# A change to a kernel

A Trainium2 kernel in raw Bass. Each change is traced through the code before it is run; then its result is given, and at the end why.

## The inputs

From the reference program:

~~~python
kernel_name = 'mk_adaln_d1_jaxref_r4_10b095'
~~~

The reference program's inputs, by name, type and shape:

~~~text
L0_attn_x: float32 [8, 1024, 512]
L0_attn_w_q: float32 [512, 512]
L0_attn_b_q: float32 [512]
L0_attn_w_k: float32 [512, 512]
L0_attn_b_k: float32 [512]
L0_attn_w_v: float32 [512, 512]
L0_attn_b_v: float32 [512]
L0_attn_w_o: float32 [512, 512]
L0_attn_b_o: float32 [512]
L0_ffn_gate_w: float32 [32, 512]
L0_ffn_bias_corr: float32 [32]
L0_ffn_up_w: float32 [32, 256, 512]
L0_ffn_down_w: float32 [32, 512, 256]
L0_ffn_shared_up_w: float32 [1024, 512]
L0_ffn_shared_down_w: float32 [512, 1024]
L0_c: float32 [8, 512]
L0_wmod: float32 [512, 3072]
~~~

## The kernel

This version passes the check below. Parts that the changes do not touch are left out, as marked.

~~~python
import numpy as np
import concourse.bass as bass
from concourse import mybir
from contextlib import ExitStack
FP32 = mybir.dt.float32
F32R = mybir.dt.float32r
BF16 = mybir.dt.bfloat16
I32 = mybir.dt.int32
U32 = mybir.dt.uint32
ALU = mybir.AluOpType
ACT = mybir.ActivationFunctionType
AX = mybir.AxisListType
P = 128
NB, S, D = 8, 1024, 512
T = NB * S
DK = D // P
HD = 32
NG = D // P
GH = P // HD
UNIT = 512
UT = UNIT // P
HALVES = S // UNIT
NE, NGR, EPG = 32, 8, 4
TOPG, TOPK = 4, 4
HID, HS, CAP = 256, 1024, 256
ROUTE_SCALE = 2.5
# ... lines 27 to 31 left out
def raw(ap):
    return ap.bitcast(FP32)
class Chain:
    def __init__(self, eng, sem, base):
        self.eng, self.sem, self.base, self.n = eng, sem, base, 0
# ... lines 37 to 39 left out
    def wait(self):
        self.sem.wait(self.eng, self.base + self.n)
class Sem:
    def __init__(self, sem, credit):
        self.sem, self.credit = sem, credit
    def wait(self, eng, value):
        low = value if isinstance(value, int) else value.min_val
        if isinstance(value, int) and value <= 0:
            return
        assert isinstance(value, int) or low + self.credit > 0, (self.sem, low)
        eng.wait_ge(self.sem, value + self.credit)
def hold(eng, sem, value, mark):
    sem.wait(eng, value)
    eng.sem_inc(mark.sem, 1)
# ... lines 54 to 56 left out
    def sb(self, name, shape, dt):
        return self.ctx.enter_context(self.nc.sbuf_tensor(self.prefix + name, shape, dt))
    def ps(self, name, shape=(P, 512), dt=FP32):
        return self.ctx.enter_context(self.nc.psum_tensor(self.prefix + name, list(shape), dt))
    def sem(self, name, credit=None):
        sem = Sem(self.ctx.enter_context(self.nc.semaphore(self.prefix + name)),
                  self.credit if credit is None else credit)
        self.all.append(sem)
        return sem
    def sems(self, name, n, credit=None):
        return [self.sem(f"{name}{i}", credit) for i in range(n)]
    def give_credit(self, eng):
        for sem in self.all:
# ... lines 70 to 178 left out
def stage_qkv(nc, x, wqkvT, bqk, bv, mod_dram, qk_dram, v_dram):
    with ExitStack() as ctx:
        s = Scope(nc, ctx, "qkv_")
        x_sb = [s.sb(f"x{p}", [P, UT, D], FP32) for p in range(2)]
        wraw = s.sb("wraw", [P, DK, D], FP32)
        w_hi = [s.sb(f"w_hi{j}", [P, DK, D], F32R) for j in range(3)]
        w_lo = [s.sb(f"w_lo{j}", [P, DK, D], F32R) for j in range(3)]
        hT_hi = [s.sb(f"hT_hi{p}", [P, DK, UNIT], F32R) for p in range(2)]
        hT_lo = [s.sb(f"hT_lo{p}", [P, DK, UNIT], F32R) for p in range(2)]
# ... lines 188 to 190 left out
        ident = s.sb("ident", [P, P], FP32)
# ... lines 192 to 196 left out
        RING, BANKS = 4, 6
# ... lines 198 to 200 left out
        ps_t = [s.ps(f"ps_t{n}") for n in range(2)]
        ps_m = [s.ps(f"ps_m{n}") for n in range(BANKS)]
        w_loaded, w_hi_done, w_lo_done = s.sem("w_loaded"), s.sem("w_hi_done"), s.sem("w_lo_done")
        consts, pool_own, dve_own = s.sem("consts"), s.sem("pool_own"), s.sem("dve_own")
        x_in, mod_in = s.sems("x_in", 2), s.sem("mod_in")
        var_done, std_done, norm_done, h_done = s.sem("var"), s.sem("std"), s.sem("norm"), s.sem("h")
        mul_done = s.sem("mul")
        tr_done, hi_done, lo_done = s.sem("tr"), s.sem("hi"), s.sem("lo")
# ... lines 209 to 213 left out
        LAST = NB - 1
# ... lines 215 to 221 left out
        def _(sp):
            s.give_credit(sp)
            def load_x(b, half):
                src = x[bass.ds(b, 1), half * UNIT:(half + 1) * UNIT, :]
                sp.dma_start(x_sb[half][:, :, :], src.rearrange("o (t p) d -> p (o t) d", p=P)).then_inc(x_in[half].sem, 16)
            def load_mod(b):
                for m, j in enumerate((M_SA, M_CA)):
                    sp.dma_start(mod[:, m, :], mod_dram[bass.ds(b, 1), j, :].broadcast_to([P, D])).then_inc(mod_in.sem, 16)
# ... lines 230 to 238 left out
            def body(b, half, more):
                u = b * HALVES + half
                if more or half == 0:
                    if not isinstance(b, int) or b < LAST:
                        tr_done.wait(sp, DK * (u + 1))
                        load_x(b + 1, half)
                        if half == 0:
                            h_done.wait(sp, UT * (u + 2))
                            load_mod(b + 1)
                for n in range(NQK):
                    elo_done.wait(sp, NQK * u + n + 1)
                    which, g = (QHI, n) if n < NG else (KHI, n - NG)
                    for part, tile in ((0, out_hi), (1, out_lo)):
                        dst = qk_dram[which + part, bass.ds(b * NG + g, 1), :, half * UNIT:(half + 1) * UNIT]
                        sp.dma_start(dst.rearrange("o p t -> (o p) t"), raw(tile[n % RING][:, :])).then_inc(qk_out[n % RING].sem, 16)
                for t in range(UT):
                    ev_done.wait(sp, UT * u + t + 1)
                    tok = half * UNIT + t * P
                    dst = v_dram[bass.ds(b * NG, NG), tok:tok + P, :]
                    sp.dma_start(dst.rearrange("g t j -> t g j"),
                                 out_v[t][:, :].rearrange("p (g j) -> p g j", g=NG)).then_inc(v_out[t].sem, 16)
# ... lines 260 to 266 left out
        def _(pool):
# ... lines 268 to 277 left out
            def body(b, half, more):
                if more:
                    u = b * HALVES + half
                    modulate(u + 1, 1 - half, b + half)
            steps(pool, body)
        @block.scalar
        def _(act):
# ... lines 285 to 292 left out
            def body(b, half, more):
                u = b * HALVES + half
                mm_done.wait(act, NM * (u - 1))
                for k in range(DK):
                    tr_done.wait(act, DK * u + k + 1)
                    act.activation(hT_hi[half][:, k, :], ps_t[k % 2][:, :], ACT.Copy).then_inc(hi_done.sem, 1)
                if more:
                    root(u + 1)
                for n in range(NQK):
                    mm_done.wait(act, NM * u + n + 1)
                    use = (NQK // RING) * u + n // RING
                    qk_out[n % RING].wait(act, 32 * use)
                    act.activation(out_hi[n % RING][:, :], ps_m[n % BANKS][:, :], ACT.Identity,
                                   bias=bqk_sb[:, n:n + 1]).then_inc(ehi_done.sem, 1)
            steps(act, body)
        @block.vector
        def _(dve):
# ... lines 310 to 330 left out
            def body(b, half, more):
                u = b * HALVES + half
                for k in range(DK):
                    hi_done.wait(dve, DK * u + k + 1)
                    dve.tensor_tensor(hT_lo[half][:, k, :], ps_t[k % 2][:, :], raw(hT_hi[half][:, k, :]),
                                      ALU.subtract).then_inc(lo_done.sem, 1)
                if more:
                    layernorm(u + 1, 1 - half, b + half)
                for n in range(NQK):
                    ehi_done.wait(dve, NQK * u + n + 1)
                    dve.scalar_tensor_tensor(out_lo[n % RING][:, :], ps_m[n % BANKS][:, :], bqk_sb[:, n:n + 1],
                                             raw(out_hi[n % RING][:, :]), op0=ALU.add, op1=ALU.subtract).then_inc(elo_done.sem, 1)
                for t in range(UT):
                    mm_done.wait(dve, NM * u + NQK + t + 1)
                    v_out[t].wait(dve, 16 * u)
                    dve.tensor_tensor(out_v[t][:, :], ps_m[(NQK + t) % BANKS][:, :], bv_sb[:, :], ALU.add).then_inc(ev_done.sem, 1)
            steps(dve, body)
        @block.tensor
        def _(pe):
            pool_own.wait(pe, 2)
            def body(b, half, more):
# ... lines 352 to 381 left out
def stage_attention(nc, qk_dram, v_dram, o_dram):
# ... lines 383 to 389 left out
    with ExitStack() as ctx:
# ... lines 391 to 403 left out
        ones = s.sb("ones", [P, HD], FP32)
        ident = s.sb("ident", [P, P], FP32)
# ... lines 406 to 412 left out
        pool_own, consts, ln_done, rec_done, mark = (s.sem(n) for n in ("pool_own", "consts", "ln", "rec", "mark"))
# ... lines 414 to 421 left out
        HT = UNIT // P
# ... lines 423 to 440 left out
        def steps(step):
            LOOPS = (GROUPS - 3) // SLOT - 1
            def run(eng):
                first = Group(0, 0, 0)
# ... lines 445 to 459 left out
        def _(sp):
            s.give_credit(sp)
            def load(G):
                for tile, parts in ((qs, (QHI, QHI, QLO)), (ks, (KHI, KLO, KHI))):
                    for r, part in enumerate(parts):
                        src = qk_dram[part, bass.ds(G.g, 1), :, :].rearrange("o (h d) t -> d (o h) t", d=HD)
                        sp.dma_start(raw(tile[G.slot][r * HD:(r + 1) * HD, :, :]), src).then_inc(q_in[G.slot].sem, 16)
                src = v_dram[bass.ds(G.g, 1), :, :].rearrange("o (k p) j -> p (o k) j", p=P)
# ... lines 468 to 497 left out
        def _(pool):
# ... lines 499 to 536 left out
        def _(act):
            act.preload_act_table_set("natural_log_exp_and_others")
            def take(group, qh, c):
                pv_done.wait(act, NC * group.g + c + 1)
                olo_done.wait(act, QH * group.g + qh - 1)
                act.activation(total_sb[qh][:, :], ps_sum[:, :], ACT.Copy).then_inc(t_free.sem, 1)
# ... lines 543 to 572 left out
        def _(dve):
# ... lines 574 to 577 left out
            def step(cur, prev):
# ... lines 579 to 584 left out
                def negate():
# ... lines 586 to 591 left out
                    dve.scalar_tensor_tensor(m_lo[:, :], top, -1.0, raw(m_hi[:, :]),
                                             op0=ALU.mult, op1=ALU.subtract).then_inc(mlo_done.sem, 1)
# ... lines 594 to 609 left out
        def _(pe):
            consts.wait(pe, 1)
            def step(cur, prev):
                def scores(lo, hi):
                    for i in range(lo, hi):
# ... lines 615 to 618 left out
                        top, bank = (t + 1) * P, ps_s[i % 2]
# ... lines 620 to 623 left out
                        pe.matmul(bank[:, t * P:top], ident16[:, :], mask_q[:, :], start=False, stop=True).then_inc(s_done.sem, 1)
# ... lines 625 to 637 left out
                def total(group, c):
# ... lines 639 to 641 left out
                    accumulate(c, ps_sum, lambda h: ones[:, :]).then_inc(pv_done.sem, 1)
                def turn():
                    max_done.wait(pe, N1 * (cur.g + 1))
                    pe.transpose(ps_s[0][0:GH * KT, 0:P], rowmax[:, :], ident[:, :]).then_inc(mt_done.sem, 1)
# ... lines 646 to 673 left out
                        if group and h == 2:
                            total(group, (c - 1) % NC)
                if not cur:
                    weigh(prev, NC - 1)
                    total(prev, NC - 1)
# ... lines 679 to 697 stand in the diff
        bo_sb = s.sb("bo", [P, D], FP32)
        bias_sb = s.sb("bias", [P, NE], FP32)
        ident = s.sb("ident", [P, P], FP32)
        before = s.sb("before", [P, P], BF16)
        ones = s.sb("ones", [P, P], BF16)
        stats, tmp = s.sb("stats", [P, UT, 6], FP32), s.sb("tmp", [P, UT, 3], FP32)
        mv, std, rstd = s.sb("mv", [P, UT, 2], FP32), s.sb("std", [P, UT], FP32), s.sb("rstd", [P, UT], FP32)
        UG = UT * NGR
        score, biased = s.sb("score", [P, UT, NE], FP32), s.sb("biased", [P, UT, NE], FP32)
        masked = s.sb("masked", [P, UT, NE], FP32)
# ... lines 708 to 711 left out
        chosen = s.sb("chosen", [P, UG], I32)
        top, top_idx = s.sb("top", [P, UT, 8], FP32), s.sb("top_idx", [P, UT, 8], U32)
        expert = s.sb("expert", [P, UT, TOPK], FP32)
        iota_i, iota = s.sb("iota_i", [P, NE], I32), s.sb("iota", [P, NE], FP32)
        onehot, picked = s.sb("onehot", [P, UT, TOPK, NE], FP32), s.sb("picked", [P, UT, TOPK, NE], FP32)
        weight, den = s.sb("weight", [P, UT, TOPK], FP32), s.sb("den", [P, UT], FP32)
        sel, sel_acc = s.sb("sel", [P, UT, NE], BF16), s.sb("sel_acc", [P, NE], BF16)
        sel_sum = s.sb("sel_sum", [P, NE], FP32)
        place, over = s.sb("place", [P, UT, TOPK], FP32), s.sb("over", [P, UT, TOPK], FP32)
        tok_i, tok = s.sb("tok_i", [P, UT], I32), s.sb("tok", [P, UT], FP32)
        slot = [s.sb(f"slot{p}", [P, UT * TOPK], I32) for p in range(2)]
        info = [s.sb(f"info{p}", [P, UT * TOPK, 2], FP32) for p in range(2)]
# ... lines 724 to 731 stand in the diff
        mul_done, h_done = s.sem("mul"), s.sem("h")
        tr_done, hi_done, lo_done = s.sem("tr"), s.sem("hi"), s.sem("lo")
        gate_done, score_done, sel_done, pos_done = s.sem("gate"), s.sem("score"), s.sem("sel"), s.sem("pos")
# ... lines 735 to 760 stand in the diff
            def load_o(b, half):
                for part, tile in ((0, o_hi), (1, o_lo)):
                    src = o_dram[part, bass.ds(b * NG, NG), :, half * UNIT:(half + 1) * UNIT]
                    sp.dma_start(raw(tile[:, :, :]), src.rearrange("g p t -> p g t")).then_inc(o_in.sem, 16)
            def load_x(b, half):
                src = x[bass.ds(b, 1), half * UNIT:(half + 1) * UNIT, :]
                sp.dma_start(x_sb[half][:, :, :], src.rearrange("o (t p) d -> p (o t) d", p=P)).then_inc(x_in[half].sem, 16)
            def load_mod(b):
                for m, j in enumerate((M_GA, M_CB, M_SB)):
                    sp.dma_start(mod[:, m, :], mod_dram[bass.ds(b, 1), j, :].broadcast_to([P, D])).then_inc(mod_in.sem, 16)
            def load_gb(b):
                sp.dma_start(gb[:, :], mod_dram[bass.ds(b, 1), M_GB, :].broadcast_to([P, D])).then_inc(gb_in.sem, 16)
            def store_h2(b, half):
                u = b * HALVES + half
# ... lines 775 to 790 stand in the diff
            load_o(0, 1)
            store_h2(0, 0)
            def body(b, half, more):
                u = b * HALVES + half
                if more:
                    nb, nhalf = (b, 1) if half == 0 else (b + 1, 0)
                    if half == 0:
                        has_next2 = not (isinstance(b, int) and b == LAST)
                    else:
                        has_next2 = True
                    if has_next2:
                        proj_done.wait(sp, UT * (u + 2))
                        load_o(b + 1, half)
                    store_h2(nb, nhalf)
                    if half == 0 and has_next2:
                        load_mod(b + 1)
                out_done.wait(sp, UT * (u + 1))
                dst = out[bass.ds(u * UNIT, UNIT), :]
                sp.dma_start(dst.rearrange("(t p) d -> p t d", p=P), x_sb[half][:, :, :]).then_inc(x_out[half].sem, 16)
                if not (isinstance(b, int) and b == LAST):
                    x_out[half].wait(sp, 16 * (b + 1))
# ... lines 812 to 818 stand in the diff
                x_out[p].wait(sp, 16 * NB)
                scattered[p].wait(sp, 16 * UT * TOPK * NB)
        @block.gpsimd
        def _(pool):
            n = make_identity(pool, ident, pool_own, 0)
            pool.memset(ones[:, :], 1.0).then_inc(pool_own.sem, 1)
            pool.memset(before[:, :], 1.0).then_inc(pool_own.sem, 1)
            pool_own.wait(pool, n + 2)
            pool.affine_select(out=before[:, :], in_=before[:, :], compare_op=ALU.is_gt, fill=0.0, base=0,
                               pattern=[[1, P]], channel_multiplier=-1).then_inc(pool_own.sem, 1)
            pool.iota(earlier_i[:, :, :], pattern=[[1, NGR], [-1, NGR]], base=0, channel_multiplier=0)
            pool.iota(iota_i[:, :], pattern=[[1, NE]], base=0, channel_multiplier=0)
            pool.iota(tok_i[:, :], pattern=[[P, UT]], base=0, channel_multiplier=1).then_inc(iotas.sem, 1)
            def modulate(b, half):
                u = b * HALVES + half
                for t in range(UT):
                    norm_done.wait(pool, UT * u + t + 1)
                    ht = h2[:, t, :]
                    pool.tensor_tensor(ht, ht, mod[:, 1, :], ALU.mult).then_inc(mul_done.sem, 1)
                    mul_done.wait(pool, UT * u + t + 1)
                    pool.tensor_tensor(ht, ht, mod[:, 2, :], ALU.add).then_inc(h_done.sem, 1)
            modulate(0, 0)
            def body(b, half, more):
# ... lines 842 to 883 stand in the diff
            iotas.wait(dve, 1)
            dve.tensor_single_scalar(earlier[:, :, :], earlier_i[:, :, :], 0, op=ALU.is_gt)
            dve.tensor_copy(iota[:, :], iota_i[:, :])
# ... lines 887 to 895 stand in the diff
                u = b * HALVES + half
                chain = Chain(dve, dve_own, LINKS * u)
                xs = x_sb[half]
                x_in[half].wait(dve, 16 * (b + 1))
                mod_in.wait(dve, 48 * (b + 1))
                for t in range(UT):
                    proj_done.wait(dve, UT * u + t + 1)
                    dve.tensor_tensor(att[:, :], ps_m[t % RING][:, :], bo_sb[:, :], ALU.add).then_inc(att_done.sem, 1)
                    att_done.wait(dve, UT * u + t + 1)
                    chain.done(dve.tensor_tensor(att[:, :], att[:, :], mod[:, 0, :], ALU.mult))
# ... lines 906 to 909 left out
                chain.done(last)
                chain.wait()
                combine_stats(chain, stats, mv, tmp).then_inc(var_done.sem, 1)
                std_done.wait(dve, u + 1)
# ... lines 914 to 920 stand in the diff
                                      ALU.subtract, ALU.mult).then_inc(norm_done.sem, 1)
            def groups(t):
                return t.rearrange("p (t g) -> p t g", t=UT)
            def choose(u):
# ... lines 925 to 990 stand in the diff
                dve.tensor_tensor(pairs[:, :, :, 1], weight[:, :, :], den[:, :].unsqueeze(2).broadcast_to([P, UT, TOPK]), ALU.mult)
                dve.tensor_copy(pairs[:, :, :, 0], tok[:, :].unsqueeze(2).broadcast_to([P, UT, TOPK]))
                dve.tensor_reduce(sel_sum[:, :], sel[:, :, :].rearrange("p t e -> p e t"), axis=AX.X, op=ALU.add)
                dve.drain()
                dve.tensor_tensor(sel_acc[:, :], sel_acc[:, :], sel_sum[:, :], ALU.add)
                dve.tensor_reduce(place[:, :, :], picked[:, :, :, :], axis=AX.X, op=ALU.add)
                dve.tensor_scalar_add(tok[:, :], tok[:, :], float(UNIT))
                dve.drain()
                dve.tensor_scalar(over[:, :, :], place[:, :, :], float(CAP), float(SLOTS), ALU.is_ge, ALU.mult)
# ... lines 1000 to 1023 stand in the diff
                    if t:
                        out_done.wait(dve, UT * u + t)
# ... lines 1026 to 1033 stand in the diff
            def exact(bank, pairs):
                for i, (a, c) in enumerate(pairs):
                    for j, (m, n) in enumerate(THREE):
                        last = pe.matmul(bank, a[m], c[n], start=i + j == 0, stop=i + 1 == len(pairs) and j == 2)
                return last
            def project(b, half, free):
                u = b * HALVES + half
                o_in.wait(pe, 32 * (u + 1))
                for t in range(UT):
                    free(t)
                    cols = slice(t * P, (t + 1) * P)
# ... lines 1045 to 1062 stand in the diff
                    last = exact(ps_g[:, t * NE:(t + 1) * NE], [((hT_hi[:, k, cols], hT_lo[:, k, cols]), (gt_hi[:, k, :], gt_lo[:, k, :]))
                                                               for k in range(DK)])
                last.then_inc(gate_done.sem, 1)
                for n in range(UP):
                    if n < RING:
                        fin_done.wait(pe, UT * (u - 1) + n + 1)
                    else:
                        relu_done.wait(pe, UP * u + n - RING + 1)
                    cols = slice(n * P, (n + 1) * P)
                    exact(ps_m[n % RING][:, :], [((up_hi[:, k, cols], up_lo[:, k, cols]), (hT_hi[:, k, :], hT_lo[:, k, :]))
# ... lines 1073 to 1079 stand in the diff
                    else:
                        relu_done.wait(pe, UP * (u + 1))
# ... lines 1082 to 1097 stand in the diff
    NK = NB + 1
    with ExitStack() as ctx:
        s = Scope(nc, ctx, "exp_")
        two, ring = range(2), range(R)
        upr, dnr = ([s.sb(f"{n}{p}", sh, FP32) for p in two] for n, sh in (("upr", [P, DK, HID]), ("dnr", [P, HT, D])))
        up_hi, up_lo = ([s.sb(f"{n}{p}", [P, DK, HID], F32R) for p in two] for n in ("up_hi", "up_lo"))
        dn_hi, dn_lo = ([s.sb(f"{n}{p}", [P, HT, D], F32R) for p in two] for n in ("dn_hi", "dn_lo"))
        info = s.sb("info", [P, NE * J, 2], FP32)
        tok_all = s.sb("tok_all", [P, NE * J], I32)
        batch_i = s.sb("batch_i", [P, NE * J], I32)
        batch = s.sb("batch", [P, NE * J], FP32)
# ... lines 1109 to 1119 left out
        relu = s.sb("relu", [P, HT, CAP], FP32)
        a_hi, a_lo = ([s.sb(f"{n}{p}", [P, HT, CAP], F32R) for p in two] for n in ("a_hi", "a_lo"))
        y = [s.sb(f"y{p}", [P, J, D], FP32) for p in two]
        ident = s.sb("ident", [P, P], FP32)
        ps_t = [s.ps(f"ps_t{n}") for n in range(2)]
        ps_u, ps_o = s.ps("ps_u"), s.ps("ps_o", (NK, CAP))
        ps_y, ps_g = ([s.ps(f"{n}{j}") for j in range(J)] for n in ("ps_y", "ps_g"))
        w_in = s.sems("w_in", 2)
        consts, pool_own, iota_done = s.sem("consts"), s.sem("pool_own"), s.sem("iota")
        x_in, added = s.sems("x_in", R, credit=0), s.sem("added", credit=0)
# ... lines 1130 to 1133 left out
        tr_done, xhi_done, xlo_done = s.sem("tr"), s.sem("xhi"), s.sem("xlo")
        up_done, relu_done, sq_done = s.sem("up"), s.sem("relu"), s.sem("sq")
        ahi_done, alo_done = s.sem("ahi"), s.sem("alo")
        ot_done, oht_done, gate_done = s.sem("ot"), s.sem("oht"), s.sem("gate")
# ... lines 1138 to 1150 left out
        def _(sp):
            s.give_credit(sp)
            sp.dma_start(info[:, :, :], info_dram.rearrange("(n p) c -> p n c", p=P)).then_inc(consts.sem, 16)
            sp.dma_start(gb[:, :], mod_dram[:, M_GB, :]).then_inc(consts.sem, 16)
            def load(e, p):
                uplo_done.wait(sp, e - 1)
                dnlo_done.wait(sp, e - 1)
                sp.dma_start(upr[p][:, :, :], e_upT[bass.ds(e, 1), :, :].rearrange("o (k p) n -> p (o k) n", p=P)).then_inc(w_in[p].sem, 16)
                sp.dma_start(dnr[p][:, :, :], e_downT[bass.ds(e, 1), :, :].rearrange("o (k p) n -> p (o k) n", p=P)).then_inc(w_in[p].sem, 16)
# ... lines 1160 to 1165 left out
        def _(pool):
# ... lines 1167 to 1180 left out
            def body(e, r):
                if not isinstance(e, int) or e + R < NE:
                    gather(e + R, r)
                add(e, r)
# ... lines 1185 to 1192 left out
            added.wait(pool, 16 * J * NE)
        @block.scalar
        def _(act):
            consts.wait(act, 32)
            act.activation(gb_hi[:, :], gb[:, :], ACT.Copy).then_inc(gb_hi_done.sem, 1)
            def body(e, r, i):
                half = i * (R // 2)
                if live(e + 2):
                    w_in[r % 2].wait(act, 32 * (half + (r + 2) // 2 + 1))
                    up_done.wait(act, e + 1)
                    act.activation(up_hi[r % 2][:, :, :], upr[r % 2][:, :, :], ACT.Copy).then_inc(uphi_done.sem, 1)
                if live(e + 1):
                    q = (r + 1) % 2
                    y_mm.wait(act, J * e)
                    act.activation(dn_hi[q][:, :, :], dnr[q][:, :, :], ACT.Copy).then_inc(dnhi_done.sem, 1)
                if live(e + 2):
                    for n in range(2):
                        tr_done.wait(act, 2 * (e + 2) + n + 1)
                        act.activation(xT_hi[r % 2][:, 2 * n:2 * n + 2, :].rearrange("p k c -> p (k c)"), ps_t[n][:, :], ACT.Copy).then_inc(xhi_done.sem, 1)
                if live(e + 1):
                    up_done.wait(act, e + 2)
                    alo_done.wait(act, e + 1)
                    act.activation(relu[:, :, :].rearrange("p n c -> p (n c)"), ps_u[:, :], ACT.Relu).then_inc(relu_done.sem, 1)
                    sq_done.wait(act, e + 2)
                    act.activation(a_hi[q][:, :, :], relu[:, :, :], ACT.Copy).then_inc(ahi_done.sem, 1)
                if live(e):
                    y_done.wait(act, J * e)
                    for j in range(J):
                        g_mm.wait(act, J * e + j + 1)
                        act.activation(gate[:, j, :], ps_g[j][:, :], ACT.Copy).then_inc(gate_done.sem, 1)
                if live(e + 1):
                    ot_done.wait(act, e + 2)
                    act.activation(onehotT[q][:, :], ps_o[:, :], ACT.Copy).then_inc(oht_done.sem, 1)
            steps(act, body)
        @block.vector
        def _(dve):
            consts.wait(dve, 32)
# ... lines 1230 to 1239 left out
            dve.tensor_tensor(gb_lo[:, :], gb[:, :], raw(gb_hi[:, :]), ALU.subtract).then_inc(gb_done.sem, 1)
            slots_done.wait(dve, 1)
            def body(e, r, i):
                if live(e + 1):
                    n, q = (r + 1) % R, (r + 1) % 2
                    cols = bass.ds((e + 1) * J, J)
# ... lines 1246 to 1279 left out
        def _(pe):
# ... lines 1281 to 1283 left out
            def body(e, r, i):
# ... lines 1285 to 1328 left out
def build(nc, x, cT, wmod, wqkvT, bqk, bv, woT, bo, gateT, bias, sh_upT, sh_downT, e_upT, e_downT, out):
    mod_dram = nc.dram_tensor("mod_rows", [NB + 1, 6, D], FP32, kind="Internal").ap()
    qk_dram = nc.dram_tensor("qk_parts", [4, NB * NG, P, S], FP32, kind="Internal").ap()
    v_dram = nc.dram_tensor("v_rows", [NB * NG, S, P], FP32, kind="Internal").ap()
    o_dram = nc.dram_tensor("o_parts", [2, NB * NG, P, S], FP32, kind="Internal").ap()
# ... lines 1334 to 1369 left out
~~~

## The check

Each version is built for the chip and then run in the instruction-level simulator with its race detector on. The run must end, and the outputs must be finite and agree with the reference within bounds. A version can fail by a data race, a semaphore race, a deadlock, NaN or inf, wrong values, a read of memory that it has not written, or a refusal by the build. The simulator fills memory that was never written with NaN and refuses most reads of bytes that still belong to an earlier tile.

## Change 1, to the kernel above

~~~diff
--- before.py
+++ after.py
@@ -679,19 +679,20 @@
             steps(step)(pe)
 def stage_project_route_shared(nc, x, o_dram, mod_dram, woT, bo, gateT, bias, upT, downT, h2_dram, info_dram, out):
     UP = HS // P
-    RING = 4
+    RING, RELU = 4, 2
     with ExitStack() as ctx:
         s = Scope(nc, ctx, "ffn_")
         wo_hi, wo_lo = s.sb("wo_hi", [P, DK, D], F32R), s.sb("wo_lo", [P, DK, D], F32R)
         up_hi, up_lo = s.sb("up_hi", [P, DK, HS], F32R), s.sb("up_lo", [P, DK, HS], F32R)
         dn_hi, dn_lo = s.sb("dn_hi", [P, UP, D], F32R), s.sb("dn_lo", [P, UP, D], F32R)
+        gt_raw = s.sb("gt_raw", [P, DK * NE], FP32)
         gt_hi, gt_lo = s.sb("gt_hi", [P, DK, NE], F32R), s.sb("gt_lo", [P, DK, NE], F32R)
         o_hi, o_lo = s.sb("o_hi", [P, NG, UNIT], F32R), s.sb("o_lo", [P, NG, UNIT], F32R)
         x_sb = [s.sb(f"x{p}", [P, UT, D], FP32) for p in range(2)]
         h2 = s.sb("h2", [P, UT, D], FP32)
         hT_hi, hT_lo = s.sb("hT_hi", [P, DK, UNIT], F32R), s.sb("hT_lo", [P, DK, UNIT], F32R)
         a_hi, a_lo = s.sb("a_hi", [P, UP, UNIT], F32R), s.sb("a_lo", [P, UP, UNIT], F32R)
-        relu = [s.sb(f"relu{i}", [P, UNIT], FP32) for i in range(2)]
+        relu = [s.sb(f"relu{n}", [P, UNIT], FP32) for n in range(RELU)]
         att = s.sb("att", [P, D], FP32)
         mod = s.sb("mod", [P, 3, D], FP32)
         gb = s.sb("gb", [P, D], FP32)
@@ -724,8 +725,11 @@
         ps_t = [s.ps(f"ps_t{n}") for n in range(2)]
         ps_m = [s.ps(f"ps_m{n}") for n in range(RING)]
         ps_g, ps_pos = s.ps("ps_g"), s.ps("ps_pos")
-        wraw = (h2, x_sb[1])
-        w_in, w_hi_done, w_lo_done = s.sems("w_in", 2), s.sem("w_hi"), s.sem("w_lo")
+        half_tiles = [t[:, n:n + 2, :].rearrange("p a b -> p (a b)") for t in (x_sb[1], h2) for n in (0, 2)]
+        x_lower, x_upper, h_lower, h_upper = range(4)
+        PLACES = (x_lower, x_upper, 4, h_lower, h_upper) + 3 * (x_lower, x_upper)
+        wraw = half_tiles + [gt_raw[:, :]]
+        w_in, w_hi_done, w_lo_done = s.sems("w_in", len(wraw)), s.sem("w_hi"), s.sem("w_lo")
         consts, pool_own, iotas, mark = s.sem("consts"), s.sem("pool_own"), s.sem("iotas"), s.sem("mark")
         o_in, x_in, mod_in, gb_in = s.sem("o_in"), s.sems("x_in", 2), s.sem("mod_in"), s.sem("gb_in")
         dve_own, var_done, std_done, norm_done = s.sem("dve_own"), s.sem("var"), s.sem("std"), s.sem("norm")
@@ -735,26 +739,32 @@
         up_done, relu_done = s.sem("up"), s.sem("relu")
         sq_done, ahi_done, alo_done = s.sem("sq"), s.sem("ahi"), s.sem("alo")
         proj_done, att_done = s.sem("proj"), s.sem("att")
+        chosen_done = s.sem("chosen")
         down_done, fin_done, out_done = s.sem("down"), s.sem("fin"), s.sem("out")
         slot_done, slot_free = s.sem("slot"), s.sem("slot_free")
         h2_out, x_out, scattered = s.sem("h2_out"), s.sems("x_out", 2), s.sems("scattered", 2, credit=0)
         block = ctx.enter_context(nc.Block())
         LAST = NB - 1
+        CHOICE_STEPS = 4
+        TURNS = ((), (0,), (1, 2, 3), ())
         def steps(eng, body):
-            with eng.Fori(0, LAST) as b:
+            for half in range(HALVES):
+                body(0, half, True)
+            with eng.Fori(1, LAST) as b:
                 for half in range(HALVES):
                     body(b, half, True)
             for half in range(HALVES):
                 body(LAST, half, half + 1 < HALVES)
-        def piece(src, hi, lo, k0, k1):
-            return src.rearrange("(k p) n -> p k n", p=P)[:, k0:k1, :], hi[:, k0:k1, :], lo[:, k0:k1, :]
-        pieces = [piece(woT, wo_hi, wo_lo, 0, DK), piece(gateT, gt_hi, gt_lo, 0, DK)]
-        pieces += [piece(upT, up_hi, up_lo, k, k + 2) for k in range(0, DK, 2)]
-        pieces += [piece(downT, dn_hi, dn_lo, k, k + 4) for k in range(0, UP, 4)]
-        NW = len(pieces)
+        def pieces_of(src, hi, lo, rows):
+            src = src.rearrange("(k p) n -> p k n", p=P)
+            return [tuple(t[:, k:k + rows, :] for t in (src, hi, lo)) for k in range(0, hi.shape[1], rows)]
+        parts = [pieces_of(woT, wo_hi, wo_lo, 2), pieces_of(gateT, gt_hi, gt_lo, DK),
+                 pieces_of(upT, up_hi, up_lo, 1), pieces_of(downT, dn_hi, dn_lo, 2)]
+        pieces = sum(parts, [])
+        NW, NW_UP, NW_H = len(pieces), sum(map(len, parts[:3])), 5
         def raw_piece(n):
             k, w = pieces[n][1].shape[1:]
-            return wraw[n % 2][:, :, :].rearrange("p a b -> p (a b)")[:, 0:k * w].rearrange("p (a b) -> p a b", a=k)
+            return wraw[PLACES[n]][:, 0:k * w].rearrange("p (a b) -> p a b", a=k)
         @block.sync
         def _(sp):
             s.give_credit(sp)
@@ -775,16 +785,21 @@
                 h_done.wait(sp, UT * (u + 1))
                 dst = h2_dram[bass.ds(u * UNIT, UNIT), :]
                 sp.dma_start(dst.rearrange("(t p) d -> p t d", p=P), h2[:, :, :]).then_inc(h2_out.sem, 16)
+            def load_w(n):
+                before = [m for m in range(n) if PLACES[m] == PLACES[n]]
+                if before:
+                    w_lo_done.wait(sp, before[-1] + 1)
+                sp.dma_start(raw_piece(n), pieces[n][0]).then_inc(w_in[PLACES[n]].sem, 16)
+            for n in range(3):
+                load_w(n)
             load_o(0, 0)
             load_x(0, 0)
+            sp.dma_start(bo_sb[:, :], bo[:, :].broadcast_to([P, D])).then_inc(consts.sem, 16)
             load_mod(0)
+            for n in range(3, NW):
+                load_w(n)
+            sp.dma_start(bias_sb[:, :], bias[:, :].broadcast_to([P, NE])).then_inc(consts.sem, 16)
             load_gb(0)
-            sp.dma_start(bo_sb[:, :], bo[:, :].broadcast_to([P, D])).then_inc(consts.sem, 16)
-            sp.dma_start(bias_sb[:, :], bias[:, :].broadcast_to([P, NE])).then_inc(consts.sem, 16)
-            for n in range(NW):
-                if n >= 2:
-                    w_lo_done.wait(sp, n - 1)
-                sp.dma_start(raw_piece(n), pieces[n][0]).then_inc(w_in[n % 2].sem, 16)
             w_lo_done.wait(sp, NW)
             load_x(0, 1)
             proj_done.wait(sp, UT)
@@ -812,7 +827,8 @@
                     load_x(b + 1, half)
                     if half == 1:
                         load_gb(b + 1)
-                hold(sp, scattered[half], 16 * UT * TOPK * (b + 1), slot_free)
+                if not isinstance(b, int) or b:
+                    hold(sp, scattered[half], 16 * UT * TOPK * b, slot_free)
             steps(sp, body)
             h2_out.wait(sp, 16 * NB * HALVES)
             for p in range(2):
@@ -842,42 +858,56 @@
                 u = b * HALVES + half
                 if more:
                     modulate(*((b, 1) if half == 0 else (b + 1, 0)))
+                if not isinstance(u, int) or u:
+                    scatter(u - 1, 1 - half)
+            def scatter(u, half):
                 hold(pool, slot_done, u + 1, mark)
                 for j in range(UT * TOPK):
                     pool.indirect_dma_start(
                         info_dram[:, :], bass.IndirectOffsetOnAxis(slot[half][:, j:j + 1].bitcast(U32), 0),
                         info[half][:, j, :], None, bounds_check=SLOTS - 1, oob_is_err=False).then_inc(scattered[half].sem, 16)
             steps(pool, body)
+            scatter(NB * HALVES - 1, 1)
         @block.scalar
         def _(act):
-            for n in range(NW):
-                w_in[n % 2].wait(act, 16 * (n // 2 + 1))
-                act.activation(pieces[n][1], raw_piece(n), ACT.Copy).then_inc(w_hi_done.sem, 1)
+            def high_weights(n0, n1):
+                for n in range(n0, n1):
+                    w_in[PLACES[n]].wait(act, 16 * PLACES[:n + 1].count(PLACES[n]))
+                    act.activation(pieces[n][1], raw_piece(n), ACT.Copy).then_inc(w_hi_done.sem, 1)
+            high_weights(0, NW_UP)
             def root(u):
                 var_done.wait(act, u + 1)
                 act.activation(std[:, :], mv[:, :, 1], ACT.Sqrt).then_inc(std_done.sem, 1)
+            def turn(u):
+                for t in range(UT):
+                    tr_done.wait(act, UT * u + t + 1)
+                    act.activation(hT_hi[:, :, t * P:(t + 1) * P], ps_t[t % 2][:, :].rearrange("p (k c) -> p k c", k=DK), ACT.Copy).then_inc(hi_done.sem, 1)
             root(0)
+            turn(0)
+            high_weights(NW_UP, NW)
             def body(b, half, more):
                 u = b * HALVES + half
-                up_done.wait(act, UP * u)
-                for k in range(DK):
-                    tr_done.wait(act, DK * u + k + 1)
-                    act.activation(hT_hi[:, k, :], ps_t[k % 2][:, :], ACT.Copy).then_inc(hi_done.sem, 1)
                 down_done.wait(act, UT * u)
+                def square(n):
+                    relu_done.wait(act, UP * u + n + 1)
+                    act.activation(relu[n % RELU][:, :], relu[n % RELU][:, :], ACT.Square).then_inc(sq_done.sem, 1)
                 def high(n):
                     sq_done.wait(act, UP * u + n + 1)
-                    act.activation(a_hi[:, n, :], relu[n % 2][:, :], ACT.Copy).then_inc(ahi_done.sem, 1)
+                    act.activation(a_hi[:, n, :], relu[n % RELU][:, :], ACT.Copy).then_inc(ahi_done.sem, 1)
                 for n in range(UP):
                     up_done.wait(act, UP * u + n + 1)
-                    alo_done.wait(act, UP * u + n - 1)
-                    act.activation(relu[n % 2][:, :], ps_m[n % RING][:, :], ACT.Relu).then_inc(relu_done.sem, 1)
+                    alo_done.wait(act, UP * u + n + 1 - RELU if n >= RELU else UP * u)
+                    act.activation(relu[n % RELU][:, :], ps_m[n % RING][:, :], ACT.Relu).then_inc(relu_done.sem, 1)
                     if n:
                         high(n - 1)
+                    square(n)
                 high(UP - 1)
+                gate_done.wait(act, u + 1)
+                chosen_done.wait(act, u)
+                act.activation(score[:, :, :].rearrange("p t e -> p (t e)"), ps_g[:, 0:UT * NE], ACT.Sigmoid).then_inc(score_done.sem, 1)
                 if more:
                     root(u + 1)
-                gate_done.wait(act, u + 1)
-                act.activation(score[:, :, :].rearrange("p t e -> p (t e)"), ps_g[:, 0:UT * NE], ACT.Sigmoid).then_inc(score_done.sem, 1)
+                    turn(u + 1)
             steps(act, body)
         @block.vector
         def _(dve):
@@ -887,9 +917,11 @@
             dve.tensor_copy(tok[:, :], tok_i[:, :])
             dve.memset(sel_acc[:, :], 0.0)
             dve.memset(sel_sum[:, :], 0.0)
-            for n in range(NW):
-                w_hi_done.wait(dve, n + 1)
-                dve.tensor_tensor(pieces[n][2], raw_piece(n), raw(pieces[n][1]), ALU.subtract).then_inc(w_lo_done.sem, 1)
+            def low_weights(n0, n1):
+                for n in range(n0, n1):
+                    w_hi_done.wait(dve, n + 1)
+                    dve.tensor_tensor(pieces[n][2], raw_piece(n), raw(pieces[n][1]), ALU.subtract).then_inc(w_lo_done.sem, 1)
+            low_weights(0, NW_H)
             consts.wait(dve, 32)
             LINKS = 2 * UT + 1 + STAT_LINKS + ROOT_LINKS
             def attend(b, half):
@@ -914,7 +946,7 @@
                 var_done.wait(dve, u + 1)
                 inverse_root(chain, rstd, std, mv[:, :, 1], tmp[:, :, 0])
                 assert chain.n == LINKS
-                tr_done.wait(dve, DK * u)
+                tr_done.wait(dve, UT * u)
                 h2_out.wait(dve, 16 * u)
                 for t in range(UT):
                     dve.tensor_scalar(h2[:, t, :], xs[:, t, :], mv[:, t, 0:1], rstd[:, t:t + 1],
@@ -925,66 +957,87 @@
                 score_done.wait(dve, u + 1)
                 dve.tensor_tensor(biased[:, :, :], score[:, :, :], bias_sb[:, :].unsqueeze(1).broadcast_to([P, UT, NE]), ALU.add)
                 dve.drain()
+                yield
                 pairs = biased[:, :, :].rearrange("p t (g r) -> p (t g) r", r=EPG)
                 dve.tensor_tensor(pair_hi[:, :, :], pairs[:, :, 0::2], pairs[:, :, 1::2], ALU.max)
                 dve.tensor_tensor(pair_lo[:, :, :], pairs[:, :, 0::2], pairs[:, :, 1::2], ALU.min)
                 dve.drain()
+                yield
                 best, second, third = (grp[:, i, :] for i in range(3))
                 dve.tensor_tensor(best, pair_hi[:, :, 0], pair_hi[:, :, 1], ALU.max)
                 dve.tensor_tensor(second, pair_hi[:, :, 0], pair_hi[:, :, 1], ALU.min)
                 dve.tensor_tensor(third, pair_lo[:, :, 0], pair_lo[:, :, 1], ALU.max)
                 dve.drain()
+                yield
                 dve.tensor_tensor(second, second, third, ALU.max)
                 dve.drain()
+                yield
                 dve.tensor_tensor(best, best, second, ALU.add)
                 dve.drain()
+                yield
                 other = groups(best).unsqueeze(2).broadcast_to([P, UT, NGR, NGR])
                 own = groups(best).unsqueeze(3).broadcast_to([P, UT, NGR, NGR])
                 four = lambda t: t[:, :, :].rearrange("p (t g) h -> p t g h", t=UT)
                 dve.tensor_tensor(four(ahead), other, own, ALU.is_gt)
                 dve.tensor_tensor(four(ties), other, own, ALU.is_equal)
                 dve.drain()
+                yield
                 dve.tensor_tensor(four(ties), four(ties), earlier[:, :, :].unsqueeze(1).broadcast_to([P, UT, NGR, NGR]), ALU.mult)
                 dve.drain()
+                yield
                 dve.tensor_tensor(ahead[:, :, :], ahead[:, :, :], ties[:, :, :], ALU.add)
                 dve.drain()
+                yield
                 dve.tensor_reduce(grp[:, 2, :], ahead[:, :, :], axis=AX.X, op=ALU.add)
                 dve.memset(masked[:, :, :], 0.0)
                 dve.drain()
+                yield
                 dve.tensor_single_scalar(chosen[:, :], grp[:, 2, :], float(TOPG), op=ALU.is_lt)
                 dve.drain()
+                yield
                 dve.copy_predicated(masked[:, :, :].rearrange("p t (g r) -> p (t g) r", r=EPG),
                                     chosen[:, :].unsqueeze(2).broadcast_to([P, UG, EPG]), pairs)
                 dve.drain()
+                yield
                 for t in range(UT):
                     dve.max(top[:, t, :], masked[:, t, :])
                 dve.drain()
+                yield
                 for t in range(UT):
                     dve.max_index(top_idx[:, t, :], top[:, t, :], masked[:, t, :])
                 dve.drain()
+                yield
                 dve.tensor_copy(expert[:, :, :], top_idx[:, :, 0:TOPK])
                 dve.drain()
+                yield
                 flat = lambda t: t[:, :, :, :].rearrange("p t k e -> p (t k) e")
                 dve.tensor_tensor(flat(onehot), iota[:, :].unsqueeze(1).broadcast_to([P, UT * TOPK, NE]),
                                   expert[:, :, :].rearrange("p t k -> p (t k)").unsqueeze(2).broadcast_to([P, UT * TOPK, NE]),
                                   ALU.is_equal)
                 dve.drain()
+                yield
                 with nc.allow_low_precision("0 or 1"):
                     dve.tensor_reduce(sel[:, :, :], onehot[:, :, :, :].rearrange("p t k e -> p t e k"), axis=AX.X, op=ALU.add).then_inc(sel_done.sem, 1)
                 dve.tensor_tensor(picked[:, :, :, :], onehot[:, :, :, :], score[:, :, :].unsqueeze(2).broadcast_to([P, UT, TOPK, NE]), ALU.mult)
                 dve.drain()
+                yield
                 dve.tensor_reduce(weight[:, :, :], picked[:, :, :, :], axis=AX.X, op=ALU.add)
                 dve.drain()
+                yield
                 dve.tensor_reduce(den[:, :], weight[:, :, :], axis=AX.X, op=ALU.add)
                 dve.drain()
+                yield
                 dve.tensor_scalar_add(den[:, :], den[:, :], 1e-20)
                 dve.drain()
+                yield
                 dve.reciprocal(den[:, :], den[:, :])
                 dve.drain()
-                dve.tensor_scalar_mul(den[:, :], den[:, :], ROUTE_SCALE)
-            def give_slots(u, b, half):
+                yield
+                dve.tensor_scalar_mul(den[:, :], den[:, :], ROUTE_SCALE).then_inc(chosen_done.sem, 1)
+            def give_slots(u, half):
                 slot_free.wait(dve, u - 1)
                 pos_done.wait(dve, u + 1)
+                chosen_done.wait(dve, u + 1)
                 dve.tensor_tensor(picked[:, :, :, :], onehot[:, :, :, :],
                                   ps_pos[:, 0:UT * NE].rearrange("p (t e) -> p t e", t=UT).unsqueeze(2).broadcast_to([P, UT, TOPK, NE]), ALU.mult)
                 pairs = info[half][:, :, :].rearrange("p (t k) c -> p t k c", t=UT)
@@ -1000,24 +1053,28 @@
                 dve.scalar_tensor_tensor(place[:, :, :], expert[:, :, :], float(CAP), place[:, :, :], op0=ALU.mult, op1=ALU.add)
                 dve.drain()
                 dve.tensor_tensor(slot[half][:, :].rearrange("p (t k) -> p t k", t=UT), place[:, :, :], over[:, :, :], ALU.add).then_inc(slot_done.sem, 1)
+            def low_turned(u, t):
+                hi_done.wait(dve, UT * u + t + 1)
+                cols = slice(t * P, (t + 1) * P)
+                dve.tensor_tensor(hT_lo[:, :, cols], ps_t[t % 2][:, :].rearrange("p (k c) -> p k c", k=DK),
+                                  raw(hT_hi[:, :, cols]), ALU.subtract).then_inc(lo_done.sem, 1)
             attend(0, 0)
+            low_weights(NW_H, NW_UP)
+            for t in range(UT):
+                low_turned(0, t)
+            low_weights(NW_UP, NW)
             def body(b, half, more):
                 u = b * HALVES + half
-                for k in range(DK):
-                    hi_done.wait(dve, DK * u + k + 1)
-                    dve.tensor_tensor(hT_lo[:, k, :], ps_t[k % 2][:, :], raw(hT_hi[:, k, :]), ALU.subtract).then_inc(lo_done.sem, 1)
-                def low(n):
+                choosing = choose(u - 1) if not isinstance(u, int) or u else iter(())
+                for n in range(UP):
                     ahi_done.wait(dve, UP * u + n + 1)
-                    dve.tensor_tensor(a_lo[:, n, :], relu[n % 2][:, :], raw(a_hi[:, n, :]), ALU.subtract).then_inc(alo_done.sem, 1)
-                for n in range(UP):
-                    relu_done.wait(dve, UP * u + n + 1)
-                    dve.tensor_tensor(relu[n % 2][:, :], relu[n % 2][:, :], relu[n % 2][:, :], ALU.mult).then_inc(sq_done.sem, 1)
-                    if n:
-                        low(n - 1)
-                low(UP - 1)
+                    dve.tensor_tensor(a_lo[:, n, :], relu[n % RELU][:, :], raw(a_hi[:, n, :]), ALU.subtract).then_inc(alo_done.sem, 1)
+                    for _ in range(CHOICE_STEPS):
+                        next(choosing, None)
+                for _ in choosing:
+                    pass
                 if more:
                     attend(*((b, 1) if half == 0 else (b + 1, 0)))
-                choose(u)
                 gb_in.wait(dve, 16 * (b + 1))
                 for t in range(UT):
                     down_done.wait(dve, UT * u + t + 1)
@@ -1026,8 +1083,15 @@
                     dve.tensor_tensor(att[:, :], ps_m[t % RING][:, :], gb[:, :], ALU.mult).then_inc(fin_done.sem, 1)
                     fin_done.wait(dve, UT * u + t + 1)
                     dve.tensor_tensor(x_sb[half][:, t, :], x_sb[half][:, t, :], att[:, :], ALU.add).then_inc(out_done.sem, 1)
-                give_slots(u, b, half)
+                    if more:
+                        for t2 in TURNS[t]:
+                            low_turned(u + 1, t2)
+                if not isinstance(u, int) or u:
+                    give_slots(u - 1, 1 - half)
             steps(dve, body)
+            for _ in choose(NB * HALVES - 1):
+                pass
+            give_slots(NB * HALVES - 1, 1)
         @block.tensor
         def _(pe):
             THREE = ((0, 0), (0, 1), (1, 0))
@@ -1045,18 +1109,32 @@
                     exact(ps_m[t % RING][:, :], [((o_hi[:, g, cols], o_lo[:, g, cols]), (wo_hi[:, g, :], wo_lo[:, g, :]))
                                                  for g in range(NG)]).then_inc(proj_done.sem, 1)
             pool_own.wait(pe, 5)
-            w_lo_done.wait(pe, 1)
+            w_lo_done.wait(pe, 2)
             project(0, 0, lambda t: None)
-            w_lo_done.wait(pe, NW)
+            def turn(u, t):
+                h_done.wait(pe, UT * u + t + 1)
+                lo_done.wait(pe, UT * u + t - 1)
+                for k in range(DK):
+                    last = pe.transpose(ps_t[t % 2][:, k * P:(k + 1) * P], h2[:, t, k * P:(k + 1) * P], ident[:, :])
+                last.then_inc(tr_done.sem, 1)
+            def places(u):
+                sel_done.wait(pe, u + 1)
+                slot_done.wait(pe, u)
+                for t in range(UT):
+                    bank = ps_pos[:, t * NE:(t + 1) * NE]
+                    pe.matmul(bank, before[:, :], sel[:, t, :], start=True, stop=False)
+                    for t2 in range(t):
+                        pe.matmul(bank, ones[:, :], sel[:, t2, :], start=False, stop=False)
+                    last = pe.matmul(bank, ones[:, :], sel_acc[:, :], start=False, stop=True)
+                last.then_inc(pos_done.sem, 1)
+            for t in range(UT):
+                turn(0, t)
             def body(b, half, more):
                 u = b * HALVES + half
-                h_done.wait(pe, UT * (u + 1))
-                for k in range(DK):
-                    lo_done.wait(pe, DK * u + k - 1)
-                    for t in range(UT):
-                        last = pe.transpose(ps_t[k % 2][:, t * P:(t + 1) * P], h2[:, t, k * P:(k + 1) * P], ident[:, :])
-                    last.then_inc(tr_done.sem, 1)
-                lo_done.wait(pe, DK * (u + 1))
+                first = isinstance(u, int) and u == 0
+                lo_done.wait(pe, UT * (u + 1))
+                if first:
+                    w_lo_done.wait(pe, NW_UP)
                 score_done.wait(pe, u)
                 for t in range(UT):
                     cols = slice(t * P, (t + 1) * P)
@@ -1073,7 +1151,11 @@
                                                  for k in range(DK)]).then_inc(up_done.sem, 1)
                 if more:
                     project(*((b, 1) if half == 0 else (b + 1, 0)), lambda t: relu_done.wait(pe, UP * u + UP - RING + t + 1))
+                if not first:
+                    places(u - 1)
                 alo_done.wait(pe, UP * (u + 1))
+                if first:
+                    w_lo_done.wait(pe, NW)
                 for t in range(UT):
                     if more:
                         att_done.wait(pe, UT * (u + 1) + t + 1)
@@ -1082,16 +1164,11 @@
                     cols = slice(t * P, (t + 1) * P)
                     exact(ps_m[t % RING][:, :], [((a_hi[:, n, cols], a_lo[:, n, cols]), (dn_hi[:, n, :], dn_lo[:, n, :]))
                                                  for n in range(UP)]).then_inc(down_done.sem, 1)
-                sel_done.wait(pe, u + 1)
-                slot_done.wait(pe, u)
-                for t in range(UT):
-                    bank = ps_pos[:, t * NE:(t + 1) * NE]
-                    pe.matmul(bank, before[:, :], sel[:, t, :], start=True, stop=False)
-                    for t2 in range(t):
-                        pe.matmul(bank, ones[:, :], sel[:, t2, :], start=False, stop=False)
-                    last = pe.matmul(bank, ones[:, :], sel_acc[:, :], start=False, stop=True)
-                last.then_inc(pos_done.sem, 1)
+                    if more:
+                        for t2 in TURNS[t]:
+                            turn(u + 1, t2)
             steps(pe, body)
+            places(NB * HALVES - 1)
 def stage_experts(nc, e_upT, e_downT, h2_dram, mod_dram, info_dram, out):
     J, HT = CAP // P, HID // P
     AHEAD, R = 2, 4
~~~

### Trace

Step 1. The hunks in order.
- Setup: `RELU = 2`; new `gt_raw` [P, 128] FP32; the `relu` tiles are renamed.
- `wraw` becomes four half tiles of `x_sb[1]` and `h2` plus `gt_raw`; `PLACES` maps pieces to places; there are five `w_in` semaphores.
- `chosen_done`, `CHOICE_STEPS` and `TURNS` appear; iteration 0 of `steps` is peeled; weight pieces are smaller; `NW`, `NW_UP`, `NW_H` are set.
- SP prologue: `load_w`, with the `bo_sb`, `mod`, `bias_sb` and `gb` loads reordered around it.
- SP body: the `hold` on `scattered` moves one batch later.
- Pool: `scatter` is delayed by one unit, with a tail call.
- ACT: weights are split in two, `turn` works per token tile, Square moves here, and Sigmoid waits on `chosen_done`.
- DVE: `low_weights` is split in three; `choose` is a generator; `give_slots` is delayed; `low_turned` is new.
- PE: `turn` and `places` are new, the `w_lo_done` waits are split, transposes go per t into `ps_t`, and `ps_pos` work runs one unit late.

Step 2. Pieces and shapes. woT has DK = 4 rows of blocks in steps of 2, so pieces 0 and 1. gateT is piece 2. upT in steps of 1 gives pieces 3 to 6. downT with UP = 8 in steps of 2 gives pieces 7 to 10. So `NW` = 11, `NW_UP` = 7, `NW_H` = 5. Sizes are 2·512 = 1024, 4·32 = 128, 1·1024 and 2·512 = 1024 elements. A half tile holds 2·512 = 1024 and `gt_raw` holds 128, so every slice fits. `PLACES` evaluates to (0, 1, 4, 2, 3, 0, 1, 0, 1, 0, 1), length 11, one per piece. The indices are sound, and the added 512 bytes per partition are small.

Step 3. Do staging pieces clash in `h2`? Pieces 3 and 4 sit there. DVE runs `low_weights(0, NW_H)`, pieces 0 to 4, before `attend(0, 0)` writes `h2`. ACT's reads of them precede through `w_hi_done.wait(dve, n + 1)`. That ordering holds. For `x_sb[1]`, `load_x(0, 1)` follows `w_lo_done.wait(sp, NW)`.

Step 4. The SP prologue by hand, values without credit. `load_w(0)`, `load_w(1)` and `load_w(2)` have no predecessor in their places and issue. Then come `load_o(0, 0)`, `load_x(0, 0)`, the `bo_sb` load (`consts` +16) and `load_mod(0)`. Then `for n in range(3, NW)`:
- n = 3 and 4: places 2 and 3, no wait.
- n = 5: place 0, before = [0], waits `w_lo_done` 1.
- n = 6: place 1, before = [1], waits `w_lo_done` 2.
- n = 7: place 0, before = [0, 5], waits `w_lo_done` 6.
- n = 8: waits 7. n = 9: waits 8. n = 10: waits 9.
Only after the loop comes `sp.dma_start(bias_sb[:, :], ...).then_inc(consts.sem, 16)`, and then `load_gb(0)`.

Step 5. The DVE prologue. After `iotas.wait(dve, 1)` and the constants, `low_weights(0, NW_H)` brings `w_lo_done` to 5. The next line is the unchanged `consts.wait(dve, 32)`. Then follow `attend(0, 0)` and `low_weights(NW_H, NW_UP)`, whose first subtraction is piece 5, the one that makes `w_lo_done` 6.

Step 6. Can `consts` reach 32 while SP stands at n = 7? In this stage `consts.sem` is incremented by two lines only, `bo_sb` and `bias_sb`, both on SP. With the first landed it holds 16. The second lies behind SP's wait for `w_lo_done` 6. An engine's instruction stream runs in order, and a semaphore wait for a DMA happens on the issuing sequencer, as the Trainium skill's DMA page says, so SP cannot pass the wait to issue the bias load.

Step 7. Can `w_lo_done` reach 6 some other way? Its only increment is in `low_weights` on DVE. ACT, Pool and PE do not touch it except for PE's waits. Credit does not help: `Sem.wait` adds the same credit to the target that `give_credit` puts into the semaphore. So DVE needs 32 on `consts`, which needs SP past n = 7, which needs 6 on `w_lo_done`, which needs DVE past that very wait. The cycle is closed. In the earlier version both constant loads stood before the weight loop, so it did not exist.

Step 8. Does anything fail before this point? ACT's `high_weights(0, NW_UP)` waits on `w_in[PLACES[n]]` for 16·count: piece 5 waits for 32 on place 0. Piece 5's DMA issues only after `w_lo_done` 1, itself after ACT consumed piece 0, so no two transfers of one place are in flight together. PE starts `project(0, 0)` after `w_lo_done` 2, which covers both woT pieces. These prologue accesses are ordered.

Step 9. Build checks. `Sem.wait` asserts `low + credit > 0`. With b from 1 the dynamic u starts at 2, so `slot_free` gets u - 2, low 0, where the former loop had low -1 at the same default credit. `scattered` with credit 0 gets 16·16·b, low 256. The in-place Square reads and writes SBUF on ACT, which is legal. `ps_t` read as 4 × 128 columns stays in one 2 KiB bank. No refusal appears.

Step 10. The steady state, briefly. `TURNS` = ((), (0,), (1, 2, 3), ()) covers t2 = 0 to 3 on PE and DVE alike, and ACT's `turn` takes all four. PE's `turn(u, t)` waits `lo_done` UT·u + t - 1, which frees bank t % 2. At t2 = 2 PE waits for `lo_done` of t2 = 0; DVE issues that `low_turned` after finishing output tile 1, which PE's third down product does not block. `choose` has 21 yields against 8·4 = 32 steps, and the rest is drained. `chosen_done` orders Sigmoid's overwrite of `score`. No fault is met here, and execution would not get this far anyway.

Step 11. Weighing. One fault is certain on every schedule: the startup cycle between SP at `load_w(7)` and DVE at `consts.wait(dve, 32)`. The earlier instructions of the stage show no race or refusal. The forecast is that the run stops with SP, DVE and, behind them, the other engines waiting for ever.

Verdict before the run: it deadlocks (chance of passing: 2 in 100).

### Result

The version deadlocked.

~~~text
DeadlockException: Deadlock detected!
simulate(): machine quiescent with 45 timeline(s) still parked — deadlock:
  core 0 I-10507: parked on SemWait { wait: SyncWait { sync_type: semaphore, id: 173, ant_name: Some("ffn_w_lo"), wait_mode: sem_ge_imm, wait_value: Some(22), wait_reg: None }, receive_overhead_ns: 0 }
  core 0 I-10706: parked on SemWait { wait: SyncWait { sync_type: semaphore, id: 186, ant_name: Some("ffn_norm"), wait_mode: sem_ge_imm, wait_value: Some(17), wait_reg: None }, receive_overhead_ns: 35 }
  core 0 I-11157: parked on SemWait { wait: SyncWait { sync_type: semaphore, id: 184, ant_name: Some("ffn_var"), wait_mode: sem_ge_imm, wait_value: Some(17), wait_reg: None }, receive_overhead_ns: 8 }
[cut]
~~~

## Trying a fix

Steps 4 to 7 found this cycle. The first printed line, `ffn_w_lo` at 22, is SP at `load_w(7)`: 6 plus credit 16. `ffn_norm` and `ffn_var` at 17 wait behind DVE's stalled `attend(0, 0)`. The printed message is cut. The bias load has to precede the weight loop.

~~~diff
--- before.py
+++ after.py
@@ -796,8 +796,8 @@
             load_x(0, 0)
             sp.dma_start(bo_sb[:, :], bo[:, :].broadcast_to([P, D])).then_inc(consts.sem, 16)
+            sp.dma_start(bias_sb[:, :], bias[:, :].broadcast_to([P, NE])).then_inc(consts.sem, 16)
             load_mod(0)
             for n in range(3, NW):
                 load_w(n)
-            sp.dma_start(bias_sb[:, :], bias[:, :].broadcast_to([P, NE])).then_inc(consts.sem, 16)
             load_gb(0)
             w_lo_done.wait(sp, NW)
~~~

Both `consts` increments now issue before any weight wait, so DVE passes 32, runs `attend(0, 0)` and subtracts piece 5. `load_w(7)` then gets its count of 6, and later pieces follow `low_turned`, which needs no further load. The patch adds no buffer or increment. The risk is a second fault in the delayed routing or turns that the startup stall hid; recounting their waits finds none. Chance of passing: 88 in 100.

The patched version passed the check.

The run confirms that the startup cycle is gone and no second fault shows; it does not prove behaviour on a chip, where the patched version was not run. The patch cures the fault and gives up only the bias load's late place. "has to precede the weight loop" is too strong: issuing it before `load_w(7)` would do. So would a semaphore for the bias alone, waited on before `choose` reads `bias_sb`.

## Why change 1 failed

The deciding rule is that a wait in one engine's stream may not need an instruction that another engine issues only after a wait on the first engine's later work. It comes from the code, with the Trainium skill's DMA page adding that a wait sits on the issuing sequencer. By that rule a chip would hang as well (not run). Before the change, both constant loads stood before the weight loop, and DVE did all `NW` pieces before its `consts` wait.

The trace in hindsight. The trace's forecast was right, by the real cause. Steps 4 to 7 decided it.

Step 10 is false in one count: "`choose` has 21 yields". The printed generator has 20, the last after the `reciprocal` drain; nothing rests on it, since 8·4 = 32 steps exhaust either number. Step 1 is false where it says the `relu` tiles are renamed: the loop variable changed and `range(2)` became `range(RELU)`, and the names stay `relu0` and `relu1`. Nothing rests on that either.

The parked `ffn_var` wait agrees with ACT getting through pieces 0 to 6 and reaching `root(0)`. The pass of the patched version fits the trace's finding no second fault in the prologue or the steady state. Step 7's remark on credit rested on the body of `give_credit`, which is left out; the message's values agree with it.

To carry over. When a change splits a staging loop on one engine and moves loads around it on the issuing queue, list every wait between the split parts and check that each load it needs is issued before the queue's first wait on the later part.
